# A change to a kernel

A Trainium2 kernel in Tile. Each change is traced through the code before it is run; then its result is given, and at the end why.

## The inputs

The reference program's inputs, by name, type and shape:

~~~text
x: float32 [4, 512, 512]
ctx_1024: float32 [4, 512, 256]
L0_xattn_Wq: float32 [128, 256]
L0_xattn_bq: float32 [128]
L0_xattn_Wk: float32 [128, 256]
L0_xattn_bk: float32 [128]
L0_ffn_ln1_w: float32 [512]
L0_ffn_ln2_w: float32 [512]
L0_ffn_wq: float32 [512, 2048]
L0_ffn_wk: float32 [512, 2048]
L0_ffn_wv: float32 [512, 2048]
L0_ffn_wo: float32 [2048, 512]
L0_ffn_gate_w: float32 [16, 512]
L0_ffn_eg_w: float32 [16, 352, 512]
L0_ffn_eu_w: float32 [16, 352, 512]
L0_ffn_ed_w: float32 [16, 512, 352]
L0_ffn_sg_w: float32 [704, 512]
L0_ffn_su_w: float32 [704, 512]
L0_ffn_sd_w: float32 [512, 704]
~~~

## The kernel

This version passes the check below. Parts that the changes do not touch are left out, as marked.

~~~python
import math
from contextlib import ExitStack
import concourse.bass as bass
import concourse.tile as tile
from concourse import mybir
from concourse.masks import make_identity
from concourse._compat import with_exitstack
F16 = mybir.dt.float16
F32 = mybir.dt.float32
I32 = mybir.dt.int32
U32 = mybir.dt.uint32
AF = mybir.ActivationFunctionType
ALU = mybir.AluOpType
AX = mybir.AxisListType
P = 128
B, S, D = 4, 512, 512
T = B * S
C = D // P
NT = S // P
CC = 256 // P
H, HD = 16, 128
G = 8
HG = H // G
GW = HG * HD
E, K, I = 16, 6, 352
SI = 704
# ... lines 27 to 39 stand in the diff
PS = 4096.0
GS = 8.0
LAG = 1
MLAG = 2
PSC = 1.0 / (HS * WS)
@with_exitstack
def xattn_moe_block_kernel(ctx: ExitStack, tc: tile.TileContext, x, ctxT, wqkx, bqk, ln1, ln2,
                           wqk, wv, wo, gate, ew0, ew1, ed, sgu, sd, out, stop=None):
    nc = tc.nc
    const = ctx.enter_context(tc.tile_pool(name="const", bufs=1))
    hpool = ctx.enter_context(tc.tile_pool(name="hpool", bufs=4))
    dram = ctx.enter_context(tc.tile_pool(name="dram", bufs=1, space=bass.MemoryType.DRAM))
    psum = ctx.enter_context(tc.tile_pool(name="psum", bufs=1, space=bass.MemoryType.PSUM))
    NB = dict(a=3, s=3, w=2)
    def bank(tag, name):
        return psum.tile([P, 512], F32, tag=tag, name=name, bufs=NB[tag])
    pin = tc.keep_in_program_order
    def split(hi, lo, src, scale):
        return (nc.scalar.activation(hi, src, AF.Copy, scale=scale),
                nc.vector.scalar_tensor_tensor(lo, src, scale, hi, ALU.mult, ALU.subtract))
    def split1(hi, lo, src, eng=nc.vector):
        nc.scalar.activation(hi, src, AF.Copy)
        eng.tensor_tensor(lo, src, hi, ALU.subtract)
    def mm3(o, terms, start=True, stop=True, hold=None):
        n = len(terms)
        for j, (lh, ll, rh, rl) in enumerate(terms):
            ins = nc.tensor.matmul(o, lh, rh, start=start and j == 0, stop=False)
            if hold and j == 0:
                after(ins, hold)
            nc.tensor.matmul(o, lh, rl, start=False, stop=False)
            ins = nc.tensor.matmul(o, ll, rh, start=False, stop=stop and j == n - 1)
        return ins
    def flip(o, i):
        return nc.sync.dma_start_transpose(out=o, in_=i)
    def after(ins, first):
        tc.add_manual_dep(ins.ins, first.ins.name,
                          mybir.DependencyInfo(mybir.DependencyClass.NoSync, mybir.DependencyReason.DATA),
                          reason="order on the queue")
    mhalf = const.tile([P, NT], F32, name="mhalf")
    nc.vector.memset(mhalf, -0.5)
    def rsqrt(o, v, eps):
        n = o.shape[1]
        nc.vector.tensor_scalar(o, v, eps, None, ALU.add)
        nc.gpsimd.tensor_tensor(o, o, mhalf[:, :n], ALU.pow)
    ident = const.tile([P, P], F32, name="ident")
    make_identity(nc, ident)
    tri = const.tile([P, P], F32, name="tri")
    nc.gpsimd.memset(tri, 1.0)
    nc.gpsimd.affine_select(out=tri, in_=tri, pattern=[[1, P]], compare_op=ALU.is_gt, fill=0.0,
                            base=0, channel_multiplier=-1)
    causal = const.tile([P, S], F32, name="causal")
    nc.vector.memset(causal, 0.0)
    nc.vector.tensor_scalar(causal[:, S - P:], tri, -1e9, None, ALU.mult)
    su = const.tile([P, P], F16, name="su")
    nc.vector.tensor_copy(su, tri)
    onesm = const.tile([P, P], F16, name="onesm")
    nc.vector.memset(onesm, 1.0)
    ioi = const.tile([P, E], I32, name="ioi")
    nc.gpsimd.iota(ioi, pattern=[[1, E]], base=0, channel_multiplier=0)
    ioe = const.tile([P, E], F32, name="ioe")
    nc.vector.tensor_copy(ioe, ioi)
# ... lines 101 to 120 stand in the diff
    slotu = const.tile([P, B * NT, K], U32, name="slotu")
    macc = const.tile([P, E], F16, name="macc0")
    nc.vector.memset(macc, 0.0)
    scat = []
# ... lines 125 to 131 stand in the diff
    actx = ctx.enter_context(ExitStack())
    ap_ = actx.enter_context(tc.tile_pool(name="ap", bufs=1, side="right", reuse_waits="tile"))
    at_ = actx.enter_context(tc.tile_pool(name="at", bufs=2, side="right", reuse_waits="tile"))
    asm = actx.enter_context(tc.tile_pool(name="asm", bufs=4, side="right", reuse_waits="tile"))
    stg = bpool("stg")
    wp = bpool("wp")
    wg = bpool("wg")
    hq = bpool("hq")
    vp = bpool("vp")
    he = bpool("he")
    ht = bpool("ht")
    bsm = bpool("bsm", 5)
    xp = bpool("xp")
    x2p = bpool("x2p", 1)
# ... lines 146 to 153 left out
    split(wxp[:, 0], wxp[:, 1], wx32, WS)
    bx = ap_.tile([P, 2], F32, name="bx")
    nc.sync.dma_start(bx, bqk)
    ln1b = ap_.tile([P, D], F32, name="ln1b")
    early_st = {}
    def xattn(b):
        ct32 = ctx_load(b) if b else ct0
        xt = (ap_ if b else x2p).tile([P, NT, D], F32, tag="xt" if b else "x2", name=f"xt{b}")
        nc.sync.dma_start(xt, x[b].rearrange("(t p) d -> p t d", p=P))
        if b == 0:
            nc.sync.dma_start(ln1b, ln1.partition_broadcast(P))
            for nm, src in (("wqk0", wqk[0]), ("wv0", wv[0])):
                t = vp.tile([P, NT, 2, GW], F16, tag="vt", name=f"{nm}_st")
                early_st[nm] = t.rearrange("p t a d -> p (t a d)").bitcast(F32)
                nc.sync.dma_start(early_st[nm], src)
        ctp = ap_.tile([P, 2, CC, S], F16, name="ctp")
        for j, ins in enumerate(split(ctp[:, 0], ctp[:, 1], ct32, HS)):
# ... lines 171 to 177 stand in the diff
            n = 1024 if dt is F16 else S
            if b:
                return at_.tile([P, n], dt, tag="h" if dt is F16 else "f", name=nm)
            i = used[nm] = used.get(nm, -1) + 1
            if nm in ("lx", "hd"):
                if i % 2 == 0:
# ... lines 184 to 190 stand in the diff
                    for nm in ("lnp", "ptp"))
        rs = asm.tile([P, NT], F32, name="rs4", bufs=2)
        nb = asm.tile([P, NT], F32, name="nb4", bufs=2)
        def stats():
            mv = asm.tile([P, NT, 2], F32, name="mvs", bufs=2)
            for m in range(NT):
                st = asm.tile([P, 6], F32, name="st")
                ins = nc.vector.bn_stats(st, xt[:, m, :])
                if b == 1 and m == 0:
                    after(ins, zz["hh", 0])
                nc.vector.bn_aggr(mv[:, m, :], st)
            zz["rs", b] = nc.vector.tensor_scalar(rs, mv[:, :, 1], 1e-5, 1.0 / (WS * WS), ALU.add, ALU.mult)
            nc.gpsimd.tensor_tensor(rs, rs, mhalf, ALU.pow)
            nc.vector.scalar_tensor_tensor(nb, mv[:, :, 0], -1.0, rs, ALU.mult, ALU.mult)
        def layer_norm(m):
            lx = tmp("lx", F32)
            nc.gpsimd.tensor_scalar(lx, xt[:, m, :], rs[:, m:m + 1], nb[:, m:m + 1], ALU.mult, ALU.add)
            lh, hi, lo = pair(tmp("lh", F16))
            nc.scalar.activation(hi, xt[:, m, :], AF.Identity, bias=nb[:, m:m + 1], scale=rs[:, m:m + 1])
            (nc.gpsimd if b or m > 1 else nc.vector).tensor_tensor(lo, lx, hi, ALU.subtract)
            flip(lnp[:, :, m * P:(m + 1) * P], lh)
# ... lines 212 to 216 left out
        for a in range(2):
            ps = bank("a", f"xq{b}_{a}")
            w0 = [a * CC * P + c * P for c in range(CC)]
            mm3(ps, [(wxp[:, 0, w0[c]:w0[c] + P], wxp[:, 1, w0[c]:w0[c] + P],
                      ctp[:, 0, c, :], ctp[:, 1, c, :]) for c in range(CC)],
                hold=zz["xm", 0, 3] if b == 1 and a >= 1 else None)
            t = ap_.tile([P, 2, S], F16, name=f"xqk{a}", bufs=2)
            qf = tmp("qf", F32)
            ins = nc.vector.tensor_scalar(qf, ps, PSC, bx[:, a:a + 1], ALU.mult, ALU.add)
            if b == 0:
                after(ins, zz["rs", 0])
            split1(t[:, 0], t[:, 1], qf)
            qk.append(t)
        if b == 0:
            after(nc.vector.tensor_scalar(ln1b, ln1b, HS, None, ALU.mult), zz["rs", 0])
        yield
        for m in range(NT):
            ml = slice(m * P, (m + 1) * P)
            if b:
# ... lines 236 to 238 left out
                yield
            ps = bank("s", f"en{b}_{m}")
            mm3(ps, [(qk[0][:, 0, ml], qk[0][:, 1, ml], qk[1][:, 0], qk[1][:, 1])])
            nm = asm.tile([P, 1], F32, name="nm")
            ins = nc.vector.tensor_reduce(nm, ps, AX.X, ALU.max, negate=True)
# ... lines 244 to 247 left out
            nc.scalar.activation(pm, ps, AF.Exp, bias=nm, accum_out=sm)
# ... lines 249 to 251 left out
            pn, hi, lo = pair(tmp("pn", F16))
            zz["sm", b] = split(hi, lo, pm, rc)
            zz["ptp", b] = flip(ptp[:, :, ml], pn)
            yield
        hT[b] = hpool.tile([P, 2 * C, S], F16, tag="hT", name=f"hT{b}")
        for t in range(NT):
            ps = bank("w", f"xm{b}_{t}")
            tl = slice(t * P, (t + 1) * P)
            xv = xt[:, t, :]
            zz["xm", b, t] = mm3(ps, [(lnp[:, c, tl], lnp[:, C + c, tl], ptp[:, c], ptp[:, C + c]) for c in range(C)])
            nc.vector.scalar_tensor_tensor(xv, ps, 1.0 / (WS * PS), xv, ALU.mult, ALU.add)
# ... lines 263 to 273 left out
            nc.vector.scalar_tensor_tensor(hu, xv, mv[:, 0:1], ln1b, ALU.subtract, ALU.mult)
            yield
# ... lines 276 to 282 left out
            yield
            hh, hi, lo = pair(tmp("hh", F16))
            zz["hh", b] = split(hi, lo, hu, r2[:, 1:2])[1]
            zz["hT", b] = flip(hT[b][:, :, tl], hh)
            yield
    if stop == "A":
        for b in range(B):
            for _ in xattn(b):
                pass
        return
    bg = [xattn(b) for b in range(B)]
    def step(b, n=1):
        for _ in range(n):
            next(bg[b], None)
    step(0, 99)
# ... lines 298 to 310 stand in the diff
    gtf = gtp.rearrange("p a c e -> p a (c e)")
    for j, ins in enumerate(split(gtf[:, 0], gtf[:, 1], g32, WS)):
        after(ins, zz["sm", 0][j])
    step(1, 1 + 2 * NT)
    shx = {}
    def shared_pool():
        actx.close()
        sp = ctx.enter_context(tc.tile_pool(name="sp", bufs=1, side="right", reuse_waits="tile"))
        shx["p"] = ctx.enter_context(tc.tile_pool(name="ac0", bufs=1, side="right", reuse_waits="tile"))
        shw = shx["w"] = sp.tile([P, 2, C * 2 * SI], F16, name="shw")
        sdw = shx["d"] = sp.tile([P, 2, 6 * D], F16, name="sdw")
        for j in range(0, C * 2 * SI, 1024):
            pieces.append((shw[:, :, j:min(j + 1024, C * 2 * SI)], sgu[:, j:min(j + 1024, C * 2 * SI)]))
        for j in range(0, 6 * D, 1024):
            pieces.append((sdw[:, :, j:j + 1024], sd[:, j:j + 1024]))
    def fetch(b, pool, tag, n, src, scr, nm):
        w = pool.tile([P, 2, n], F16, tag=tag, name=f"{nm}_{b}")
# ... lines 328 to 330 left out
        first = nm in early_st
        if first:
            st_ = early_st[nm]
        else:
            st_ = stg.tile([P, 1024], F32, tag="st", name=f"{nm}_st")
            ins = nc.sync.dma_start(st_[:, :n], src)
            if nm == "wqk1":
                after(ins, zz["hT", 0])
        for j, ins in enumerate(split(w[:, 0], w[:, 1], st_[:, :n], WS)):
            if first:
                after(ins, zz["sm", 0][j])
        ins = (nc.sync if nm == "wqk0" else nc.gpsimd).dma_start(scr, w.rearrange("p a n -> p (a n)"))
        if nm == "wqk0":
            after(ins, zz["ptp", 0])
# ... lines 345 to 347 left out
    def shared_weights():
        if loaded:
            dst, st_ = loaded.pop()
            for ins in split(dst[:, 0], dst[:, 1], st_, WS):
                pin(ins)
            if not pieces:
                nc.vector.tensor_copy(dst[SR:, 0, D:], dst[:SR, 1, D:])
        if pieces:
            dst, src = pieces.pop(0)
            n = src.shape[1]
            st_ = stg.tile([P, 1024], F32, tag="st", name="shst")[:, :n]
            pin(nc.gpsimd.dma_start(st_, src))
            loaded.append((dst, st_))
    def scatter(n):
# ... lines 362 to 369 stand in the diff
            n -= 1
    scats = []
    def route1(b, x2):
        ms = bsm.tile([P, NT], F32, name="rms")
        for t in range(NT):
            sq = xp.tile([P, D], F16, tag="h2", name="rsq", bufs=1)
            nc.scalar.activation(sq, x2[:, t, :], AF.Square, scale=1.0 / math.sqrt(D),
                                 accum_out=ms[:, t:t + 1])
        rr = bsm.tile([P, NT], F32, name="rrs")
        rsqrt(rr, ms, 1e-6)
        h2T[b] = hpool.tile([P, 2 * C, S], F16, tag="hT", name=f"h2T{b}")
        for t in range(NT):
            tt = b * NT + t
# ... lines 383 to 392 stand in the diff
            nc.gpsimd.tensor_tensor(x1t, x1t, x2[:, t, :], ALU.add)
            nc.gpsimd.dma_start(r_d[b][:, t, :], x1t)
    def route2(b):
        lg = bank("s", f"lg{b}")
        for t in range(NT):
            tl = slice(t * P, (t + 1) * P)
            n = 0
            for c in range(C):
                for a in range(2):
                    for e in range(2):
                        nc.tensor.matmul(lg[:, t * E:(t + 1) * E], h2T[b][:, a * C + c, tl], gtp[:, e, c, :],
                                         start=n == 0, stop=n == 15)
                        n += 1
        bs = slice(b * NT, (b + 1) * NT)
        lgv = lg[:, :NT * E].rearrange("p (t e) -> p t e", e=E)
        mx = rp.tile([P, NT], F32, name="gmx", bufs=1)
        nc.vector.tensor_reduce(mx, lgv, AX.X, ALU.max)
        pr = rp.tile([P, NT, E], F32, name="gpr", bufs=1)
        nc.vector.tensor_tensor(pr, lgv, mx.unsqueeze(2).to_broadcast([P, NT, E]), ALU.subtract)
        nc.scalar.activation(pr, pr, AF.Exp, scale=PSC)
        sm = rp.tile([P, NT], F32, name="gsm", bufs=1)
        nc.vector.tensor_reduce(sm, pr, AX.X, ALU.add)
        rc = rp.tile([P, NT], F32, name="grc", bufs=1)
        nc.vector.reciprocal(rc, sm)
        nc.vector.tensor_tensor(pr, pr, rc.unsqueeze(2).to_broadcast([P, NT, E]), ALU.mult)
        v8 = rp.tile([P, NT, 8], F32, name="v8", bufs=1)
        i8 = rp.tile([P, NT, 8], U32, name="i8", bufs=1)
# ... lines 420 to 422 left out
        sv = rp.tile([P, NT], F32, name="gsv", bufs=1)
        nc.vector.tensor_reduce(sv, v8[:, :, :K], AX.X, ALU.add)
        rv = rp.tile([P, NT], F32, name="grv", bufs=1)
        nc.vector.reciprocal(rv, sv)
        ix = rp.tile([P, NT, K], F32, name="ix", bufs=1)
        nc.vector.tensor_copy(ix, i8[:, :, :K])
        oh = rp.tile([P, NT * K, E], F32, name="oh", bufs=1)
        nc.vector.tensor_tensor(
            oh, ix.rearrange("p t k -> p (t k)").unsqueeze(2).to_broadcast([P, NT * K, E]),
            ioe.unsqueeze(1).to_broadcast([P, NT * K, E]), ALU.is_equal)
        mf = rp.tile([P, NT, E], F32, name="mf", bufs=1)
        nc.vector.tensor_reduce(mf, oh.rearrange("p (t k) e -> p t e k", k=K), AX.X, ALU.add)
        mm = rp.tile([P, NT, E], F16, name="mm", bufs=1)
        nc.vector.tensor_copy(mm, mf)
        cs = mf
        for sft in (1, 2, 4, 8):
            nx = rp.tile([P, NT, E], F32, name="rcs", bufs=2)
            nc.vector.tensor_copy(nx[:, :, :sft], cs[:, :, :sft])
            nc.gpsimd.tensor_tensor(nx[:, :, sft:], cs[:, :, sft:], cs[:, :, :E - sft], ALU.add)
            cs = nx
        nc.gpsimd.tensor_tensor(cs, cs, mf, ALU.mult)
        nc.gpsimd.tensor_tensor(pr, pr, rv.unsqueeze(2).to_broadcast([P, NT, E]), ALU.mult)
        zz[b] = oh, mm, cs, pr
    def route3(b):
        nonlocal macc
        oh, mm, cs, pr = zz[b]
        bs = slice(b * NT, (b + 1) * NT)
        rk = bank("s", f"rk{b}")
# ... lines 451 to 465 left out
        for dst, val in ((slot, rb), (cw, pr)):
# ... lines 467 to 477 left out
    def values(b, g):
# ... lines 479 to 481 left out
        for t2 in range(0, NT, 2):
            if t2:
                yield
            ps = bank("a", f"v{b}_{g}_{t2}").rearrange("p (t d) -> p t d", t=2)
# ... lines 486 to 490 left out
    def queries(b, h):
        hb = hT[b]
        wt = fetch(b, wp, "wqk", 1024, wqk[h], wqk_d[h], f"wqk{h}").rearrange("p l (a c d) -> p l a c d", a=2, c=C)
# ... lines 494 to 502 left out
        for a, ps in enumerate(pss):
# ... lines 504 to 506 left out
    def scores(b, h):
        qk = qks[b, h]
        pt = pts[b, h] = ht.tile([P, 2 * NT, S], F16, tag="pt", name="pt")
        for t in range(NT):
            w = (t + 1) * P
            tl = slice(t * P, w)
            if t == 2:
                ps = low
            else:
                ps = bank("s", f"sc{b}_{h}_{t}")
            if t == 0:
                low, ps = ps[:, P:], ps[:, :P]
# ... lines 519 to 521 left out
            nm = bsm.tile([P, 1], F32, name="bnm")
# ... lines 523 to 529 left out
            pn = he.tile([P, 2 * w], F16, tag=f"pn{t}", name=f"pn{t}")
# ... lines 531 to 545 left out
    def project(b, g):
# ... lines 547 to 551 left out
        for t in range(NT):
            tl = slice(t * P, (t + 1) * P)
            ps = bank("w", f"wo{b}_{g}_{t}")
# ... lines 555 to 560 left out
            accs[b] = pool.tile([P, NT, D], F32, tag="hT", name=f"acc{b}")
            nc.sync.dma_start(accs[b], r_d[b])
        return accs[b]
    SH = S // 2
    def gate_up(b, half, hid, tmp):
        shw = shx["w"]
        cl = slice(half * SH, (half + 1) * SH)
        hs = hid().rearrange("p (i a s) -> p i a s", i=6, a=2)
        for ic in range(6):
            R = P if ic < 5 else SR
            def proj(ps, a):
                o0 = ic * 8 * P + a * C * P
# ... lines 573 to 575 left out
            sg, hf = t[:, :SH], t[:, SH:]
            pg = bank("a", f"sg{b}_{half}_{ic}")[:, :SH]
            proj(pg, 0)
            nc.scalar.activation(sg[:R], pg[:R], AF.Silu, scale=PSC)
            if ic < 5:
                pu = bank("w", f"su{b}_{half}_{ic}")[:, :SH]
# ... lines 582 to 592 left out
    def shared_down(b, half, hs, last=False):
        sdw = shx["d"]
        acc = residual(b)
        for t in range(half * NT // 2, (half + 1) * NT // 2):
            tl = slice(t * P - half * SH, (t + 1) * P - half * SH)
            ps = bank("s", f"sy{b}_{t}")
            mm3(ps, [(hs[:, ic, 0, tl], hs[:, ic, 1, tl],
                      sdw[:, 0, ic * D:(ic + 1) * D], sdw[:, 1, ic * D:(ic + 1) * D]) for ic in range(5)], stop=False)
            nc.tensor.matmul(ps, hs[:, 5, 0, tl], sdw[:, 0, 5 * D:], start=False, stop=False)
            nc.tensor.matmul(ps, hs[:SR, 5, 1, tl], sdw[:SR, 0, 5 * D:], start=False, stop=True)
            nc.vector.scalar_tensor_tensor(acc[:, t], ps, 1.0 / (GS * WS), acc[:, t], ALU.mult, ALU.add)
            if last:
                store(b * NT + t, acc[:, t])
    def early():
        return (lambda: ht.tile([P, 2 * NT, S], F16, tag="pt", name="hs0").rearrange("p k s -> p (k s)")[:, :12 * SH],
                lambda: stg.tile([P, 1024], F32, tag="st", name="sg0")[:, :2 * SH])
    NH = B * H
    for n in range(NH + LAG):
        if n < NH:
            b, h = divmod(n, H)
            if h == 0:
                for j in range(1, b + 1):
                    step(j, 99)
                if b == B - 1:
                    shared_pool()
            parts = [queries(b, h)]
            if h % HG == 0:
                parts.append(values(b, h // HG))
# ... lines 621 to 624 left out
            for p in parts:
                for _ in p:
# ... lines 627 to 634 left out
        if 0 <= m < NH:
# ... lines 636 to 638 left out
                    project(b, 0)
                project(b, h // HG)
            if n == NH:
                hs0.append(gate_up(0, 1, *early()))
            if h == H - 1:
                route1(b, x2s[b])
                if stop == "B":
                    nc.sync.dma_start(out[b].rearrange("(t p) d -> p t d", p=P), x2s[b])
        if m >= H:
            b, h = divmod(m - H, H)
            if h == 3:
                route2(b)
            elif h == 4:
                route3(b)
            scatter(2)
            shared_weights()
        if n < NH:
            b, h = divmod(n, H)
            step(min(b + 1, B - 1), 2 if h < 10 else 1)
    if stop == "B":
        return
    for half in range(2):
        shared_down(0, half, hs0[half])
    bctx.close()
    st2 = ctx.enter_context(tc.tile_pool(name="st2", bufs=2, side="right", reuse_waits="tile"))
    def shared_up(b, half):
        return gate_up(b, half, lambda: st2.tile([P, 12 * SH], F16, name="hs"),
                       lambda: st2.tile([P, 2 * SH], F32, name="sgt"))
    def shared(b, half):
        shared_down(b, half, shared_up(b, half))
    route2(B - 1)
    route3(B - 1)
# ... lines 671 to 717 stand in the diff
    mt = ms1.tile([P, E], F32, name="mt")
    nc.vector.tensor_reduce(mt, gt, AX.X, ALU.add)
    cs = mt
    for sft in (1, 2, 4, 8):
        nx = ms1.tile([P, E], F32, name=f"cs{sft}")
        nc.vector.tensor_copy(nx[:, :sft], cs[:, :sft])
        nc.vector.tensor_tensor(nx[:, sft:], cs[:, sft:], cs[:, :E - sft], ALU.add)
        cs = nx
    tot = ms1.tile([1, 1], I32, name="tot")
    nc.vector.tensor_copy(tot, cs[0:1, E - 1:E])
    fl = ms1.tile([P, E], F32, name="fl")
    nc.vector.tensor_scalar(fl, cs, iop, None, ALU.is_le)
    ex = ms1.tile([P, 1], F32, name="ex")
    nc.vector.tensor_reduce(ex, fl, AX.X, ALU.add)
    nc.vector.tensor_tensor(fl, fl, mt, ALU.mult)
    eb = ms1.tile([P, 1], F32, name="eb")
    nc.vector.tensor_reduce(eb, fl, AX.X, ALU.add)
# ... lines 735 to 853 stand in the diff
            acc = residual(tt // NT)[:, tt % NT]
# ... lines 855 to 897 stand in the diff
def host_layout(i):
    import numpy as np
    f = {k: np.asarray(v) for k, v in i.items()}
    g = lambda n: f["L0_ffn_" + n]
    r = {}
    r["x"] = f["x"]
    r["ctxT"] = f["ctx_1024"].transpose(0, 2, 1).reshape(B, CC, P, S).transpose(0, 2, 1, 3)
    r["wqkx"] = np.stack([_pc(f["L0_xattn_Wq"].T, CC), _pc(f["L0_xattn_Wk"].T, CC)], 1)
    r["bqk"] = np.stack([f["L0_xattn_bq"], f["L0_xattn_bk"]], 1)
    r["ln1"] = g("ln1_w")
    r["ln2"] = g("ln2_w")
    r["wqk"] = np.stack([g(n).reshape(C, P, H, HD).transpose(2, 1, 0, 3) for n in ("wq", "wk")], 2)
    r["wv"] = g("wv").reshape(C, P, G, GW).transpose(2, 1, 0, 3)
    r["wo"] = g("wo").reshape(G, HG, P, D).transpose(0, 2, 1, 3)
# ... lines 912 to 919 stand in the diff
    cols = [w[:, :, j * P:(j + 1) * P].reshape(P, C * P) for j in range(5) for w in (sg, su)]
    cols.append(np.concatenate([sg[:, :, 5 * P:], su[:, :, 5 * P:]], 2).reshape(P, C * P))
    r["sgu"] = np.concatenate(cols, 1)
    r["sd"] = _pc(np.pad(g("sd_w").T, ((0, 6 * P - SI), (0, 0))), 6).reshape(P, 6 * D)
    return {k: np.ascontiguousarray(v) for k, v in r.items()}
_OUTS = [((B, S, D), "float32")]
def kernel(**inputs):
    import numpy as _np
    import concourse.bacc as _bacc
    import concourse.tile as _tile
    from concourse import mybir as _mybir
    from concourse.bass_utils import run_bass_kernel_spmd as _run
    nc = _bacc.Bacc("TRN2", target_bir_lowering=False, num_devices=1)
    arrays, args = {}, []
    for name, a in host_layout(inputs).items():
        arrays[f"in_{name}_dram"] = a
        args.append(nc.dram_tensor(f"in_{name}_dram", a.shape, _mybir.dt.from_np(a.dtype), kind="ExternalInput").ap())
    for i, (shape, dtype) in enumerate(_OUTS):
        dt = _mybir.dt.from_np(_np.dtype(dtype))
        args.append(nc.dram_tensor(f"out_{i}_dram", shape, dt, kind="ExternalOutput").ap())
# ... lines 940 to 943 left out
~~~

## The check

Each version is built for the chip and then run in the instruction-level simulator with its race detector on. The run must end, and the outputs must be finite and agree with the reference within bounds. A version can fail by a data race, a semaphore race, a deadlock, NaN or inf, wrong values, a read of memory that it has not written, or a refusal by the build. The simulator fills memory that was never written with NaN and refuses most reads of bytes that still belong to an earlier tile. Tile gives a tile its slot at its first write; tiles of one tag take their slots in the order in which the code first writes them, while other ready work may be reordered; a deadlock over slots is found when the kernel is built. The race detector takes semaphore waits and drains, with what follows from them, as order. Queue order serves between TensorE's matmuls and transposes, except in the row-tile case below; on another engine it does not order a compute instruction's write after an earlier compute instruction's read, whatever the distance. It also counts as data races, when nothing orders them, two engines on one PSUM bank and 32-partition quadrant, reads included; two matmuls from different row tiles of one tiling mode into one bank and quadrant; and two Pool instructions in which different Q7 cores both read or both write the same 16 partitions, the cores being counted from each operand's start partition. A wait on an engine's compute instruction covers its earlier compute instructions. Most reads of SBUF or PSUM bytes last written under another tensor's name are refused, padding included.

## Change 1, to the kernel above

~~~diff
--- before.py
+++ after.py
@@ -27,13 +27,14 @@
 G2 = 2 * I
 IP = 3 * P
 SR = SI - 5 * P
-SCAP = 6
-XN = 8
-ON = 61
 LB = T // P
-NS = E * SCAP
-XB = XN * P + 1
-YX = XB + NS * P
+CAP = 832
+FB = CAP // P
+HB = CAP - FB * P
+CUTS = (0, FB // 2 * P, CAP)
+CW = CAP - CUTS[1]
+ON = 60
+ROWS = E * T + 1
 WS = 256.0
 HS = 16.0
 VS = 64.0
@@ -101,20 +102,19 @@
     kp1 = const.tile([P, K], F32, name="kp1")
     nc.vector.tensor_scalar(kp1, ioe[:, :K], 1.0, None, ALU.add)
     ebase = const.tile([P, E], F32, name="ebase")
-    nc.vector.tensor_scalar(ebase, ioe, float(T), None, ALU.mult)
-    tokid = const.tile([P, B * NT], I32, name="tokid")
-    nc.gpsimd.iota(tokid, pattern=[[P, B * NT]], base=0, channel_multiplier=1)
+    nc.vector.tensor_scalar(ebase, ioe, float(T), 1.0, ALU.mult, ALU.add)
+    iopi = const.tile([P, 1], I32, name="iopi")
+    nc.gpsimd.iota(iopi, pattern=[[0, 1]], base=0, channel_multiplier=1)
     iop = const.tile([P, 1], F32, name="iop")
-    nc.vector.tensor_copy(iop, tokid[:, 0:1])
+    nc.vector.tensor_copy(iop, iopi)
     hid_d = [dram.tile([P, NT, D], F32, name=f"hid_d{b}") for b in range(B)]
     x1_d = [dram.tile([P, NT, D], F32, name=f"x1_d{b}") for b in range(B)]
     wqk_d = [dram.tile([P, 2048], F16, name=f"wqk_d{h}") for h in range(H)]
     wv_d = [dram.tile([P, 8 * GW], F16, name=f"wv_d{g}") for g in range(G)]
     wo_d = [dram.tile([P, 2 * HG * D], F16, name=f"wo_d{g}") for g in range(G)]
-    h2_d = dram.tile([T + 1, 2 * D], F16, name="h2_d")
+    xs_d = dram.tile([ROWS, 2 * D], F16, name="xs_d")
     r_d = [dram.tile([P, NT, D], F32, name=f"r_d{b}") for b in range(B)]
-    l_d = dram.tile([(E * LB + 1) * P, 1], I32, name="l_d")
-    y_d = dram.tile([YX + (ON - XN) * P, D], F32, name="y_d")
+    y_d = dram.tile([ROWS, D], F32, name="y_d")
     cw = const.tile([P, B * NT, K], F32, name="cw")
     tid = const.tile([P, B * NT, K], F32, name="tid")
     slot = const.tile([P, B * NT, K], F32, name="slot")
@@ -125,7 +125,9 @@
     zz = {}
     hT = [None] * B
     h2T = [None] * B
-    rp = ctx.enter_context(tc.tile_pool(name="rp", bufs=1))
+    rctx = ctx.enter_context(ExitStack())
+    rp = rctx.enter_context(tc.tile_pool(name="rp", bufs=1, reuse_waits="tile"))
+    h2ps = {}
     bctx = ctx.enter_context(ExitStack())
     def bpool(name, bufs=2):
         return bctx.enter_context(tc.tile_pool(name=name, bufs=bufs, reuse_waits="tile"))
@@ -171,7 +173,7 @@
             if b == 1:
                 after(ins, zz["sm", 0][j])
         spare = dict(pm=[(he, "pe3"), (xp, "h2"), (he, "pe3"), (xp, "x1t")],
-                     lx=[(wg, "wo")], pn=[(hq, "qk0"), (hq, "qk1")], lh=[(he, "pn3"), (xp, "h2p")])
+                     lx=[(wg, "wo")], pn=[(hq, "qk0"), (hq, "qk1")], lh=[(he, "pn3"), (rp, "h2p")])
         spare.update(hu=spare["pm"], qf=spare["pm"], hd=spare["lx"], hh=spare["lh"])
         used = {}
         def tmp(nm, dt):
@@ -184,7 +186,7 @@
                     used[nm, 0] = wg.tile([P, 1024], F32, tag="wo", name=nm)
                 return used[nm, 0][:, i % 2 * S:(i % 2 + 1) * S]
             pool, tag = spare[nm][i % len(spare[nm])]
-            return pool.tile([P, n], dt, tag=tag, name=nm, bufs=1 if tag in ("h2", "x1t") else None)
+            return pool.tile([P, n], dt, tag=tag, name=nm, bufs={"h2": 1, "x1t": 1, "h2p": 4}.get(tag))
         def pair(t):
             return t, t[:, :S], t[:, S:]
         lnp, ptp = ((ap_ if b else ht).tile([P, 2 * C, S], F16, tag=nm if b else "pt", name=f"{nm}{b}")
@@ -298,13 +300,9 @@
     ln2b = const.tile([P, D], F32, name="ln2b")
     nc.sync.dma_start(ln2b, ln2.partition_broadcast(P))
     after(nc.vector.tensor_scalar(ln2b, ln2b, HS, None, ALU.mult), zz["sm", 0][1])
-    dumi = xp.tile([P, E * LB + 1], I32, tag="x1t", name="dumi", bufs=1)
-    nc.vector.memset(dumi, T)
-    nc.gpsimd.dma_start(l_d.rearrange("(p n) o -> p (n o)", p=P), dumi)
-    zrow = const.tile([1, 2 * D], F16, name="zrow")
+    zrow = xp.tile([1, D], F32, tag="x1t", name="zrow", bufs=1)
     nc.vector.memset(zrow, 0.0)
-    nc.gpsimd.dma_start(h2_d[T:T + 1, :], zrow)
-    nc.gpsimd.dma_start(y_d[XN * P:XB, :], zrow.bitcast(F32))
+    nc.gpsimd.dma_start(y_d[0:1, :], zrow)
     g32 = const.tile([P, C * E], F32, name="g32")
     nc.sync.dma_start(g32, gate)
     gtp = const.tile([P, 2, C, E], F16, name="gtp")
@@ -362,8 +360,8 @@
         while scat and n:
             tt, k = scat.pop(0)
             ins = nc.gpsimd.indirect_dma_start(
-                out=l_d, out_offset=bass.IndirectOffsetOnAxis(ap=slotu[:, tt, k:k + 1], axis=0),
-                in_=tokid[:, tt:tt + 1], in_offset=None)
+                out=xs_d, out_offset=bass.IndirectOffsetOnAxis(ap=slotu[:, tt, k:k + 1], axis=0),
+                in_=h2ps[tt], in_offset=None)
             tc.declare_no_dep(ins.ins, group="scat", reason="the slots differ")
             tc.add_to_no_dep_group("scat", ins.ins)
             scats.append(ins)
@@ -383,10 +381,8 @@
             tl = slice(t * P, (t + 1) * P)
             h2 = xp.tile([P, D], F32, tag="h2", name="h2", bufs=1)
             nc.vector.scalar_tensor_tensor(h2, x2[:, t, :], rr[:, t:t + 1], ln2b, ALU.mult, ALU.mult)
-            h2p = xp.tile([P, 2 * D], F16, tag="h2p", name="h2p")
+            h2p = h2ps[tt] = rp.tile([P, 2 * D], F16, tag="h2p", name="h2p", bufs=4)
             split1(h2p[:, :D], h2p[:, D:], h2, nc.vector if b == B - 1 else nc.gpsimd)
-            q = nc.sync if b == B - 1 else nc.gpsimd
-            q.dma_start(h2_d[tt * P:(tt + 1) * P, :], h2p)
             zz["flip"] = flip(h2T[b][:, :, tl], h2p)
             x1t = xp.tile([P, D], F32, tag="x1t", name="x1t", bufs=1)
             nc.gpsimd.dma_start(x1t, x1_d[b][:, t, :])
@@ -671,47 +667,47 @@
     scatter(B * NT * K)
     for half in range(2):
         shared(1, half)
+    rctx.close()
+    xin = ctx.enter_context(tc.tile_pool(name="xin", bufs=3, reuse_waits="tile"))
     mw = ctx.enter_context(tc.tile_pool(name="mw", bufs=2, reuse_waits="tile"))
     mp = ctx.enter_context(tc.tile_pool(name="mp", bufs=2, reuse_waits="tile"))
     ms1 = ctx.enter_context(tc.tile_pool(name="ms1", bufs=1, reuse_waits="tile"))
-    NG = C * G2
-    def part(dst, src, first=False):
+    GA = G2 - HB
+    NA = C * GA
+    def part(dsts, src, n, first=False):
         st_ = mw.tile([P, IP * 4], F32, tag="est", name="est", bufs=3)
-        n = dst.shape[2]
         src(st_[:, :n])
-        for ins in split(dst[:, 0], dst[:, 1], st_[:, :n], WS):
-            if first:
-                pin(ins)
+        o = 0
+        for hi, lo in dsts:
+            w = math.prod(hi.shape[1:])
+            v = st_[:, o:o + w]
+            if len(hi.shape) == 3:
+                v = v.rearrange("p (a b) -> p a b", a=hi.shape[1])
+            for ins in split(hi, lo, v, WS):
+                if first:
+                    pin(ins)
+            o += w
     def weights(load, first=False):
-        wt = mw.tile([P, 2, NG], F16, name="wt")
+        wt = mw.tile([P, 2, NA], F16, name="wt")
+        wb = mw.tile([P, C, 2, HB], F16, name="wb")
         dt = mw.tile([P, 2, 3 * D], F16, name="dt")
         for j in range(2):
-            part(wt[:, :, j * G2 * 2:(j + 1) * G2 * 2], lambda o, j=j: load(o, (ew0, ew1)[j]), first)
-        part(dt, lambda o: load(o, ed), first)
-        return wt, dt
+            cl, ca = slice(j * 2, j * 2 + 2), slice(j * 2 * GA, (j + 1) * 2 * GA)
+            part([(wt[:, 0, ca], wt[:, 1, ca]), (wb[:, cl, 0], wb[:, cl, 1])],
+                 lambda o, j=j: load(o, (ew0, ew1)[j]), 2 * G2, first)
+        part([(dt[:, 0], dt[:, 1])], lambda o: load(o, ed), 3 * D, first)
+        return wt, wb, dt
     def static_weights(e):
         def load(dst, src):
             nc.sync.dma_start(dst, src[e * P:(e + 1) * P, :])
         return weights(load, e == 0)
-    lrows = l_d.rearrange("(r n) o -> r (n o)", n=P)
-    lt = ms1.tile([NS, P], I32, name="lt")
-    for e in range(E):
-        nc.sync.dma_start(lt[e * SCAP:(e + 1) * SCAP, :], lrows[e * LB:e * LB + SCAP, :])
-    ids = ms1.tile([P, NS], U32, name="ids")
-    def to_ids(dst, src, n, nm):
-        f = ms1.tile([P, P], F32, name=nm)
-        nc.vector.tensor_copy(f[:n], src)
-        ps = bank("s", nm + "p")
-        nc.tensor.transpose(ps[:, :n], f[:n], ident[:n, :n])
-        nc.vector.tensor_copy(dst, ps[:, :n])
-    to_ids(ids, lt, NS, "ltf")
     cps = bank("s", "cnt")
     nc.tensor.matmul(cps[:, :E], onesm, macc, start=True, stop=True)
     cnt = ms1.tile([P, E], F32, name="cnt")
     nc.vector.tensor_copy(cnt, cps[:, :E])
-    NL = LB - SCAP
+    NL = LB - FB
     thr = ms1.tile([P, NL], F32, name="thr")
-    nc.vector.tensor_scalar(thr, ioe[:, SCAP:], float(P), None, ALU.mult)
+    nc.vector.tensor_scalar(thr, ioe[:, FB:], float(P), float(CAP), ALU.mult, ALU.max)
     gt = ms1.tile([P, E, NL], F32, name="gt")
     nc.vector.tensor_tensor(gt, cnt.unsqueeze(2).to_broadcast([P, E, NL]),
                             thr.unsqueeze(1).to_broadcast([P, E, NL]), ALU.is_gt)
@@ -735,119 +731,141 @@
     ri = ms1.tile([P, 1], F32, name="ri")
     nc.vector.scalar_tensor_tensor(ri, ex, float(LB), iop, ALU.mult, ALU.add)
     nc.vector.tensor_tensor(ri, ri, eb, ALU.subtract)
-    nc.vector.tensor_scalar(ri, ri, float(SCAP), float(E * LB), ALU.add, ALU.min)
-    riu = ms1.tile([P, 1], U32, name="riu")
-    nc.vector.tensor_copy(riu, ri)
-    lo_ = ms1.tile([P, P], I32, name="lo_")
-    nc.gpsimd.indirect_dma_start(out=lo_, out_offset=None, in_=lrows,
-                                 in_offset=bass.IndirectOffsetOnAxis(ap=riu, axis=0))
-    oids = ms1.tile([P, P], U32, name="oids")
-    to_ids(oids, lo_, P, "lof")
+    nc.vector.tensor_scalar(ri, ri, float(FB), float(E * LB - 1), ALU.add, ALU.min)
     nc.vector.tensor_scalar(ex, ex, float(E - 1), None, ALU.min)
-    dg = ms1.tile([P, P], F16, name="dg")
-    nc.vector.tensor_scalar(dg, ident, ex, None, ALU.mult)
-    wps = bank("s", "wix")
-    nc.tensor.matmul(wps[:, :P], onesm, dg, start=True, stop=True)
-    wxf = ms1.tile([P, P], F32, name="wxf")
-    nc.vector.tensor_scalar(wxf, wps[:, :P], float(P), iop, ALU.mult, ALU.add)
-    wix = ms1.tile([P, P], U32, name="wix")
-    nc.vector.tensor_copy(wix, wxf)
+    def spread(v, base, nm):
+        dg = ms1.tile([P, P], F16, name=nm + "d")
+        nc.vector.tensor_scalar(dg, ident, v, None, ALU.mult)
+        wps = bank("s", nm + "p")
+        nc.tensor.matmul(wps[:, :P], onesm, dg, start=True, stop=True)
+        wf = ms1.tile([P, P], F32, name=nm + "f")
+        nc.vector.tensor_scalar(wf, wps[:, :P], float(P), iop, ALU.mult, ALU.add)
+        w = ms1.tile([P, P], U32, name=nm)
+        nc.vector.tensor_scalar(w, wf, base, None, ALU.add)
+        return w
+    wix = spread(ex, 0.0, "wix")
+    xix = spread(ri, 1.0, "xix")
+    xts = {}
+    def rows_in(e, h):
+        lo, hi = CUTS[h], CUTS[h + 1]
+        t = xts[e, h] = xin.tile([P, 2 * C, hi - lo], F16, tag="xT", name="xT")
+        flip(t, xs_d[1 + e * T + lo:1 + e * T + hi, :])
     nxt = static_weights(0)
+    rows_in(0, 0)
+    rows_in(0, 1)
     for half in range(2):
         shared(2, half)
-    adj = ms1.tile([P, E], F32, name="adj")
-    nc.vector.tensor_tensor(adj, cs, mt, ALU.subtract)
-    nc.vector.tensor_scalar(adj, adj, float(P), -float(SCAP * P), ALU.mult, ALU.add)
+    sf = slot.rearrange("p t k -> p (t k)")
+    shs = [P, B * NT * K]
+    rk = ms1.tile(shs, F32, name="rkk")
+    nc.vector.scalar_tensor_tensor(rk, tid.rearrange("p t k -> p (t k)"), -float(T), sf, ALU.mult, ALU.add)
+    nc.vector.tensor_scalar(rk, rk, float(CAP + 1), None, ALU.is_ge)
+    nc.vector.tensor_tensor(rk, rk, sf, ALU.mult)
     yru = ms1.tile([P, B * NT, K], U32, name="yru")
     yrc = ms1.tile([P, B * NT, K], U32, name="yrc")
-    for b in range(B):
-        sha = [P, NT * K, E]
-        sl = slice(b * NT, (b + 1) * NT)
-        tf = tid[:, sl].rearrange("p t k -> p (t k)")
-        oha = ms1.tile(sha, F32, name="oha")
-        nc.vector.tensor_tensor(oha, tf.unsqueeze(2).to_broadcast(sha), ioe.unsqueeze(1).to_broadcast(sha),
-                                ALU.is_equal)
-        nc.vector.tensor_tensor(oha, oha, adj.unsqueeze(1).to_broadcast(sha), ALU.mult)
-        bx = ms1.tile([P, NT * K], F32, name="bx")
-        nc.vector.tensor_reduce(bx, oha, AX.X, ALU.add)
-        rk = ms1.tile([P, NT * K], F32, name="rkk")
-        nc.vector.scalar_tensor_tensor(rk, tf, -float(T), slot[:, sl].rearrange("p t k -> p (t k)"),
-                                       ALU.mult, ALU.add)
-        ge = ms1.tile([P, NT * K], F32, name="ge")
-        nc.vector.tensor_scalar(ge, rk, float(SCAP * P), None, ALU.is_ge)
-        nc.vector.tensor_tensor(bx, bx, rk, ALU.add)
-        yr = ms1.tile([P, NT * K], F32, name="yr")
-        nc.vector.scalar_tensor_tensor(yr, tf, float(SCAP * P), rk, ALU.mult, ALU.add)
-        nc.vector.tensor_scalar(yr, yr, float(XB), None, ALU.add)
-        dv = ms1.tile([P, NT * K], F32, name="dv")
-        nc.vector.scalar_tensor_tensor(dv, bx, float(XN * P), yr, ALU.min, ALU.subtract)
-        nc.vector.tensor_tensor(dv, dv, ge, ALU.mult)
-        nc.vector.tensor_tensor(dv, dv, yr, ALU.add)
-        nc.vector.tensor_copy(yrc[:, sl].rearrange("p t k -> p (t k)"), dv)
-        nc.vector.scalar_tensor_tensor(ge, bx, float(XN * P), ge, ALU.is_ge, ALU.mult)
-        nc.vector.tensor_scalar(bx, bx, float(YX - 2 * XN * P), None, ALU.add)
-        nc.vector.tensor_tensor(bx, bx, ge, ALU.mult)
-        nc.vector.tensor_scalar(bx, bx, float(XN * P), None, ALU.add)
-        nc.vector.tensor_copy(yru[:, sl].rearrange("p t k -> p (t k)"), bx)
-    hns = []
-    for j in range(3):
-        t = ms1.tile([P, 2, IP], F16, name=f"hn{j}")
-        nc.vector.memset(t, 0.0)
-        hns.append(t)
+    nc.vector.tensor_copy(yru.rearrange("p t k -> p (t k)"), rk)
+    nc.vector.tensor_tensor(rk, sf, rk, ALU.subtract)
+    nc.vector.tensor_copy(yrc.rearrange("p t k -> p (t k)"), rk)
     RI = (P, P, I - 2 * P)
     pend = []
     count = [0]
-    def item(wt, dt, idx, row):
+    def gate_up_rows(wt, wb, xT, w, half):
         n = count[0]
         count[0] += 1
-        xg = mp.tile([P, 2 * D], F16, name="xg", bufs=4)
-        nc.gpsimd.indirect_dma_start(out=xg, out_offset=None, in_=h2_d,
-                                     in_offset=bass.IndirectOffsetOnAxis(ap=idx, axis=0))
-        xT = mp.tile([P, 2 * C, P], F16, name="xT", bufs=3)
-        flip(xT, xg)
-        pg = bank("a", f"g{n}")[:, :I]
-        pu = bank("w", f"u{n}")[:, :I]
+        xh, xl = [xT[:, c, :w] for c in range(C)], [xT[:, C + c, :w] for c in range(C)]
+        hT = mp.tile([P, 3, 2 * CW], F16, name="hT_e")
+        m = w - half
+        def cut(ic, R, hf):
+            nc.scalar.activation(hT[:R, ic, :w], hf, AF.Copy)
+            nc.vector.tensor_tensor(hT[:R, ic, w + half:2 * w], hf[:, :m], hT[:R, ic, :m], ALU.subtract)
+            if half:
+                nc.vector.tensor_tensor(hT[:R, ic, w:w + half], hf[:, m:], hT[:R, ic, m:w], ALU.subtract)
+        for ic in range(2):
+            pg = bank("a", f"g{n}_{ic}")[:, :w]
+            pu = bank("w", f"u{n}_{ic}")[:, :w]
+            for ps, o in ((pg, 2 * ic * P), (pu, (2 * ic + 1) * P)):
+                mm3(ps, [(wt[:, 0, c * GA + o:c * GA + o + P], wt[:, 1, c * GA + o:c * GA + o + P], xh[c], xl[c])
+                         for c in range(C)])
+            sg = mp.tile([P, CW], F32, name="sg")[:, :w]
+            nc.scalar.activation(sg, pg, AF.Silu, scale=PSC)
+            hf = mp.tile([P, CW], F32, name="hf")[:, :w]
+            nc.vector.scalar_tensor_tensor(hf, pu, GS * PSC, sg, ALU.mult, ALU.mult)
+            cut(ic, P, hf)
+        pa = bank("a", f"g{n}_2")[:, :w]
+        pb = bank("w", f"u{n}_2")[:, :w]
+        mm3(pa, [(wt[:, 0, c * GA + 4 * P:c * GA + 5 * P], wt[:, 1, c * GA + 4 * P:c * GA + 5 * P], xh[c], xl[c])
+                 for c in range(C)])
         for c in range(C):
-            for o, o0 in ((pg, c * G2), (pu, c * G2 + I)):
-                nc.tensor.matmul(o, xT[:, c], wt[:, 0, o0:o0 + I], start=c == 0, stop=False)
-                nc.tensor.matmul(o, xT[:, c], wt[:, 1, o0:o0 + I], start=False, stop=False)
-            for o, o0 in ((pg, c * G2), (pu, c * G2 + I)):
-                nc.tensor.matmul(o, xT[:, C + c], wt[:, 0, o0:o0 + I], start=False, stop=c == C - 1)
-        sg = mp.tile([P, I], F32, name="sg")
-        nc.scalar.activation(sg, pg, AF.Silu, scale=PSC)
-        hf = mp.tile([P, I], F32, name="hf")
-        nc.vector.scalar_tensor_tensor(hf, pu, GS * PSC, sg, ALU.mult, ALU.mult)
-        hn = hns[n % 3]
-        split1(hn[:, 0, :I], hn[:, 1, :I], hf)
-        hhT = mp.tile([P, 6, P], F16, name="hhT", bufs=3)
-        flip(hhT, hn.rearrange("p a d -> p (a d)"))
-        pend.append((n, hhT, dt, row))
-        down(MLAG)
-    def down(keep):
-        while len(pend) > keep:
-            n, hhT, dt, row = pend.pop(0)
-            ps = bank("s", f"y{n}")
-            mm3(ps, [(hhT[:R, ic], hhT[:R, 3 + ic], dt[:R, 0, ic * D:(ic + 1) * D], dt[:R, 1, ic * D:(ic + 1) * D])
-                     for ic, R in enumerate(RI)])
-            yt = mp.tile([P, D], F32, name="yt")
+            w2 = wb[:, c].rearrange("p a d -> p (a d)")
+            nc.tensor.matmul(pb, w2, xh[c], start=c == 0, stop=False)
+            nc.tensor.matmul(pb, w2, xl[c], start=False, stop=c == C - 1)
+        M, Q = P // 2, P // 4
+        hf = mp.tile([P, CW], F32, name="hf")[:, :w]
+        sa = mp.tile([P, CW], F32, name="sg")[:, :w]
+        nc.scalar.activation(sa[M:], pa[:M], AF.Silu, scale=PSC)
+        nc.vector.scalar_tensor_tensor(hf[:M], pa[M:], GS * PSC, sa[M:], ALU.mult, ALU.mult)
+        sb = mp.tile([P, D], F32, tag="sb", name="sb")[:, :w]
+        nc.scalar.activation(sb[:M], pb[M:], AF.Copy)
+        nc.vector.tensor_tensor(sb[:M], pb[:M], sb[:M], ALU.add)
+        nc.scalar.activation(sa[Q:M], sb[:Q], AF.Silu, scale=PSC)
+        nc.vector.scalar_tensor_tensor(hf[M:M + Q], sb[Q:M], GS * PSC, sa[Q:M], ALU.mult, ALU.mult)
+        cut(2, M + Q, hf[:M + Q])
+        return hT
+    def down_rows(dt, hT, lo, n, ll, put):
+        ps = bank("s", f"y{lo}")
+        yt = mp.tile([P, D], F32, name="yt")
+        if n == P:
+            mm3(ps, [(hT[:R, ic, lo:lo + P], hT[:R, ic, ll:ll + P],
+                      dt[:R, 0, ic * D:(ic + 1) * D], dt[:R, 1, ic * D:(ic + 1) * D]) for ic, R in enumerate(RI)])
             nc.scalar.activation(yt, ps, AF.Copy, scale=1.0 / (GS * WS))
-            nc.sync.dma_start(y_d[row:row + P, :], yt)
-    def extra_weights(o):
+        else:
+            for ic, R in enumerate(RI):
+                for a in range(2):
+                    nc.tensor.matmul(ps, hT[:R, ic, lo:lo + 2 * n], dt[:R, a, ic * D:(ic + 1) * D],
+                                     start=ic == a == 0, stop=ic == 2 and a == 1)
+            y2 = mp.tile([P, D], F32, tag="sb", name="y2")
+            nc.scalar.activation(y2[:n], ps[n:], AF.Copy, scale=1.0 / (GS * WS))
+            nc.vector.scalar_tensor_tensor(yt[:n], ps[:n], 1.0 / (GS * WS), y2[:n], ALU.mult, ALU.add)
+        put(yt[:n])
+    def flush():
+        while pend:
+            down_rows(*pend.pop(0))
+    def expert(wd, e):
+        wt, wb, dt = wd
+        def put(r):
+            return lambda yt: nc.sync.dma_start(y_d[r:r + yt.shape[0], :], yt)
+        for h in range(2):
+            w = CUTS[h + 1] - CUTS[h]
+            half = w % P
+            hT = gate_up_rows(wt, wb, xts.pop((e, h)), w, half)
+            flush()
+            for lo in range(0, w, P):
+                pend.append((dt, hT, lo, min(P, w - lo), w + half + lo, put(1 + e * T + CUTS[h] + lo)))
+            yield
+    def extra(o):
         def load(dst, src):
             nc.gpsimd.indirect_dma_start(out=dst, out_offset=None, in_=src,
                                          in_offset=bass.IndirectOffsetOnAxis(ap=wix[:, o:o + 1], axis=0))
-        return weights(load)
-    def extra(o, wd, row):
-        item(*wd, oids[:, o:o + 1], row)
+        wt, wb, dt = weights(load)
+        xg = mp.tile([P, 2 * D], F16, tag="yg", name="xg", bufs=3)
+        nc.gpsimd.indirect_dma_start(out=xg, out_offset=None, in_=xs_d,
+                                     in_offset=bass.IndirectOffsetOnAxis(ap=xix[:, o:o + 1], axis=0))
+        xT = xin.tile([P, 2 * C, P], F16, tag="xT", name="xTo")
+        flip(xT, xg)
+        hT = gate_up_rows(wt, wb, xT, P, 0)
+        def put(yt):
+            nc.gpsimd.indirect_dma_start(out=y_d, out_offset=bass.IndirectOffsetOnAxis(ap=xix[:, o:o + 1], axis=0),
+                                         in_=yt, in_offset=None)
+        down_rows(dt, hT, 0, P, P, put)
     gathered = []
     late = set(range(B * NT - NT // 2, B * NT))
     def gather(k, idx, rows, tts=range(B * NT)):
         for tt in tts:
-            yg = mp.tile([P, D], F32, name="yg", bufs=4)
+            yg = mp.tile([P, D], F32, tag="yg", name="yg", bufs=3)
             nc.gpsimd.indirect_dma_start(out=yg, out_offset=None, in_=y_d[:rows, :],
                                          in_offset=bass.IndirectOffsetOnAxis(ap=idx[:, tt, k:k + 1], axis=0))
             gathered.append((k, tt, yg))
-            add(3)
+            add(2)
     def add(keep):
         while len(gathered) > keep:
             k, tt, yg = gathered.pop(0)
@@ -855,43 +873,33 @@
             pin(nc.vector.scalar_tensor_tensor(acc, yg, cw[:, tt, k:k + 1], acc, ALU.mult, ALU.add))
             if k == K - 1 and tt not in late:
                 store(tt, acc)
-    work = []
     for e in range(E):
-        work.append((e, None))
-        if e * XN // (E - K) != (e + 1) * XN // (E - K) and e < E - K:
-            work.append((None, e * XN // (E - K)))
-    load = lambda e, o: static_weights(e) if o is None else extra_weights(o)
-    for i, (e, o) in enumerate(work):
         wd = nxt
-        for j in range(SCAP if o is None else 1):
-            if o is None:
-                n = e * SCAP + j
-                item(*wd, ids[:, n:n + 1], XB + n * P)
-            else:
-                extra(o, wd, o * P)
-            if j == 0 and i + 1 < len(work):
-                nxt = load(*work[i + 1])
-            if o is None and e > E - K and j >= MLAG:
-                gather(e - (E - K) - 1, yrc, XB + e * SCAP * P, range(4 * (j - MLAG), 4 * (j - MLAG) + 4))
+        for h, _ in enumerate(expert(wd, e)):
+            if e + 1 < E:
+                rows_in(e + 1, h)
+                if h == 0:
+                    nxt = static_weights(e + 1)
+            if e > E - K:
+                gather(e - (E - K) - 1, yrc, 1 + e * T, range(8 * h, 8 * h + 8))
     hs = shared_up(B - 1, 0)
-    down(0)
+    flush()
     add(0)
     shared_down(B - 1, 0, hs)
-    gather(K - 1, yrc, YX, range((B - 1) * NT))
+    gather(K - 1, yrc, ROWS, range((B - 1) * NT))
     add(0)
     hs = shared_up(B - 1, 1)
-    gather(K - 1, yrc, YX, range((B - 1) * NT, B * NT))
+    gather(K - 1, yrc, ROWS, range((B - 1) * NT, B * NT))
     add(0)
     shared_down(B - 1, 1, hs, last=True)
     late.clear()
     if stop is None or stop == "all":
         rv = nc.values_load(tot[0:1, 0:1], min_val=0, max_val=E * NL)
-        with tc.If(rv > XN):
-            for o in range(XN, ON):
-                extra(o, extra_weights(o), YX + (o - XN) * P)
-            down(0)
+        with tc.If(rv > 0):
+            for o in range(ON):
+                extra(o)
             for k in range(K):
-                gather(k, yru, YX + (ON - XN) * P)
+                gather(k, yru, ROWS)
             add(0)
 def _pc(a, n):
     return a.reshape(n, 128, -1).transpose(1, 0, 2)
@@ -912,8 +920,12 @@
     for n in ("wqk", "wv", "wo"):
         r[n] = r[n].reshape(r[n].shape[0], P, -1)
     r["gate"] = _pc(g("gate_w").T, C).reshape(P, C * E)
-    egu = np.concatenate([g("eg_w"), g("eu_w")], 1).transpose(0, 2, 1)
-    r["ew0"], r["ew1"] = egu.reshape(E, 2, 2, P, G2).transpose(1, 0, 3, 2, 4).reshape(2, E * P, 2 * G2)
+    eg, eu = g("eg_w"), g("eu_w")
+    cuts = (0, P, 2 * P, 2 * P + P // 2, I)
+    egu = np.concatenate([w[:, i:j] for i, j in zip(cuts, cuts[1:]) for w in (eg, eu)], 1).transpose(0, 2, 1)
+    egu = egu.reshape(E, 2, 2, P, G2).transpose(1, 0, 3, 2, 4)
+    r["ew0"], r["ew1"] = np.concatenate([egu[..., :G2 - 64].reshape(2, E * P, -1),
+                                         egu[..., G2 - 64:].reshape(2, E * P, -1)], 2)
     ed = np.pad(g("ed_w").transpose(0, 2, 1), ((0, 0), (0, IP - I), (0, 0)))
     r["ed"] = ed.reshape(E, 3, P, D).transpose(0, 2, 1, 3).reshape(E * P, 3 * D)
     sg, su = (_pc(g(n).T, C) for n in ("sg_w", "su_w"))
~~~

### Trace

**Step 1. The hunks in order.**
- Constants: `CAP = 832`, so `FB = 6`, `HB = 64`, `CUTS = (0, 384, 832)`, `CW = 448`, `ON = 60`, `ROWS = 16*2048+1 = 32769`.
- `ebase` gains 1. `tokid`, `l_d` and `h2_d` go. `xs_d` [32769, 1024] F16 and `y_d` [32769, 512] F32 come in.
- `rp` becomes a closable pool with tag `h2p`, 4 slots. The spare users of `h2p` move to it.
- The initialisation: `dumi` into `l_d` and the zero row of `h2_d` go. `y_d[0:1]` gets zeros.
- `scatter` writes whole `h2ps[tt]` rows into `xs_d`. `route1` drops its store to `h2_d`.
- The expert phase: `rctx.close()`, pool `xin`, new `weights`, `rows_in`, `gate_up_rows`, `down_rows`, `expert`, `extra`, and new `yru`/`yrc`.
- `host_layout` reorders the gate and up columns.

**Step 2. Slot numbers.** Slots are `e*T + 1 + rank`, if the left-out lines add `ebase` as before. `rk` is `slot - T*e`, that is rank+1, compared with `CAP+1 = 833`, so rank 832 and above overflow. `yrc = sf - rk*sf` becomes 0 for overflow, and row 0 of `y_d` is zero. `yru` is the complement. The largest row is 15*2048+2048 = 32768, inside `ROWS`. The numbering holds.

**Step 3. `h2p` slots against late scatters.** Batch 0 puts 24 entries in `scat` at m=20, and `scatter(2)` runs at m=20..31, twelve calls. At m=31 `route1(1)` stands before the last call, so two scatters are still unissued when the fourth `h2p` of batch 1 wants its slot. Is that a slot cycle? The last scatters need `slotu` from `route3(0)` and the old `h2p`, nothing of `route1(1)`, and they belong to the group "scat". Other ready work may move ahead of the blocked first write, so the slot can be freed. No cycle appears in the printed lines. Batch 3 gets the same at m=63, and `scatter(B*NT*K)` drains the rest before `rctx.close()`.

**Step 4. `rctx.close()` and later readers.** `slot`, `tid`, `cw` and `slotu` are in `const`. `macc` starts in `const` as `macc0`, but `route3` rebinds it in left-out lines and `cps` reads it after the close. Its pool cannot be seen, so this stays open and carries no verdict.

**Step 5. Weights layout.** Host cuts 0, 128, 256, 320, 352 give columns g128, u128, g128, u128, g64, u64, g32, u32, 704 in all. `GA = 640` takes the first six, and `wb` the last 64. Each `part` reads 1408 columns into an `est` of 1536: 1280 to `wt[:, a, ca]` and 128 to `wb[:, cl, a]` with shape [P,2,64]. `math` is imported. The widths agree.

**Step 6. `gate_up_rows`, third chunk.** `pa` rows 0-63 are gate and 64-127 up. `sa[M:]` and `pa[M:]` both start at partition 64 and write `hf[:64]`. `pb` holds high-weight products in 0-63 and low ones in 64-127. `sb[:64]` gets the low part by ScalarE, then VectorE adds `pb[:64]`, one PSUM input. `sb[32:64]` and `sa[32:64]` start in one quadrant and give `hf[64:96]`, rows 320..351, as `RI[2] = 96` wants. Each bank's VectorE read follows its ScalarE read through `sa` or `sb`.

**Step 7. `hT_e` columns.** For w=448, half=64: high in 0:448, low of the first 384 in 512:896, low of the tail in 448:512. `down_rows` for lo=0, 128, 256 uses ll=512, 640, 768. For lo=384, n=64 it takes 384:512, high rows in output 0-63 and low rows in 64-127, joined through `y2`. For w=384 the low part is 384:768. All inside `2*CW = 896`, and 448 fp32 fit one 2 KiB bank.

**Step 8. Life of tiles in the expert loop.** Two `hT_e` slots: `flush()` empties `pend` after each new `hT`, so the next trip finds one free. `static_weights(e+1)` comes after the h=0 flush, when `dt` of e-1 has been read. `xT` has three slots, with two filled before e=0 and one more after each popped use. `yg` holds at most three before `add(2)`. These close.

**Step 9. Overflow list.** Thresholds are max(768, 832)=832, then 896 and up to 1920. Six experts at 2048 rows give 60 blocks, which equals `ON`. `ri` is clipped to 255, exact in F16, so `xix` stops at 32768.

**Step 10. Who writes `xs_d` before `rows_in` reads it?** The new name can occur only in changed lines. Its one writer is `indirect_dma_start(out=xs_d, ... in_=h2ps[tt])`: 96 scatters of 128 rows, 12288 rows. `rows_in(e, h)` reads `xs_d[1 + e*T + lo:1 + e*T + hi, :]`, rows 1..384 and 385..832 of every expert, 16*832 = 13312 rows. Scattered rows of one expert fill its block from rank 0. Even with every expert filled first, at least 13312 - 12288 = 1024 of the rows read have no writer, on any input.

Was there a filler? The earlier version set `nc.vector.memset(dumi, T)` and sent it to `l_d`, so padding pointed at the zeroed row `h2_d[T]`. Both lines are removed. The only zero store left goes to `y_d[0:1, :]`. `xs_d` is its own DRAM tile and nothing clears it. So `flip(t, xs_d[...])` transposes never-written bytes, which the simulator holds as NaN, into `xT`.

**Step 11. How far does it spread?** A token is a moving column in the gate and up matmuls and an output partition in the down matmul, so the NaN stays in padding tokens. They pass through `Silu`, `hf`, `hT` and `put` into `y_d` rows that `yrc` never names. The final output could therefore be finite. The check, however, names a read of memory that the version has not written as a failure in itself, and the NaN also turns up in matmul, ScalarE and VectorE operands.

**Step 12. Remaining places.** Is the transpose legal? The source rows are 2-byte, 384 or 448 of them, both multiples of 16, and the destination is SBUF on SP, as the Trainium skill's DMA page asks. For gathers, k=e-11 names an expert no higher than e-1, whose second half was flushed at h=0; `y_d[:1+e*T]` covers it. `h2p` adds 8192 bytes in `rp`, and 4096 in `xp` and 2048 in `zrow` go; the total cannot be formed.

**Step 13. Weighing.** The certain fault is step 10: by count alone at least 1024 rows of `xs_d` are read unwritten, first met at or soon after the first expert whose count is below 832. `macc` is only an open question. The forecast is a failure as a read of never-written memory, possibly reported as NaN on the way. A pass remains possible only if reads of padding rows go unremarked.

Verdict before the run: it reads memory that it has not written, or goes out of bounds (chance of passing: 17 in 100).

### Result

The version produced NaN or inf.

~~~text
NonfiniteError: xs_d_135 has 36864 nan elements, 8.035714285714286%
~~~

## Trying a fix

Step 10 found it: the message's 36864 NaN elements are 36 rows of 1024, and 8.035714% makes the read 448 rows, so `rows_in(e, 1)` met an expert with 796 tokens. `xs_d` needs zeros before any scatter, up to rank 2047, since `extra` reads padding too.

~~~diff
--- before.py
+++ after.py
@@ -301,7 +301,9 @@
     nc.sync.dma_start(ln2b, ln2.partition_broadcast(P))
     after(nc.vector.tensor_scalar(ln2b, ln2b, HS, None, ALU.mult), zz["sm", 0][1])
-    zrow = xp.tile([1, D], F32, tag="x1t", name="zrow", bufs=1)
+    zrow = xp.tile([P, 2 * D], F16, tag="x1t", name="zrow", bufs=1)
     nc.vector.memset(zrow, 0.0)
-    nc.gpsimd.dma_start(y_d[0:1, :], zrow)
+    nc.gpsimd.dma_start(y_d[0:1, :], zrow[0:1, :].bitcast(F32))
+    for r in range(1, ROWS, P):
+        nc.sync.dma_start(xs_d[r:r + P, :], zrow)
     g32 = const.tile([P, C * E], F32, name="g32")
     nc.sync.dma_start(g32, gate)
~~~

The 256 stores cover rows 1 to 32768, and the scatters, whose group lifts order only among themselves, must wait for them, so every row read holds a token or zeros. `zrow` stays at 2048 bytes per partition, the size of its tag. New risks are the long fill before the scatters and the slot of `x1t`. The larger doubt is a fault hidden until now, such as `macc` after `rctx.close()` or the overflow branch. Chance of passing: 77 in 100.

The patched version passed the check.

The run confirms that the zero stores cure the fault: they write the padding instead of hiding its read. The patched version was not run on a chip. "met an expert with 796 tokens" is likely, since the message names neither instruction nor expert. The first scatters give up their freedom to start before the fill, which also covers rows that tokens later overwrite. Whether the run entered `tc.If(rv > 0)`, where `extra` reads padding, is not shown.

## Why change 1 failed

The rule that decides the case is the stated check's: the simulator holds memory that was never written as NaN, and most reads of it, this transposing DMA's included, fail, whether or not the value reaches the output. Before the change, padding indices led to one zeroed row. A block read at fixed capacity has no such stand-in.

On a chip, stale padding stays in its own matmul column and output partition, and lands in `y_d` rows that `yrc` does not name. By the code only the checker objects.

The trace in hindsight. The forecast was right about the failure and its cause; the verdict line named a read of unwritten memory, and the report came as NaN, as step 13 allowed. Step 10 decided it, and its count holds. The spread through later operands in step 11 was not run, since the check stopped at `xs_d`. In step 5, "Each `part` reads 1408 columns" is true only of the two gate and up loads: the third call, for `dt`, reads `3 * D`, which is 1536 columns and fills `est` exactly. The slip does not touch the cause.

Step 4 left `macc` open on left-out lines. The patched version does not touch it and passed, so no fault there showed in this check, though its pool stays unseen. Steps 2 and 3 also leaned on left-out lines, for the slot values and the filling of `scat`; the pass agrees with them but does not show those lines.

To carry over. When a scatter of token rows replaces an index list whose padding pointed at a zeroed row, count the rows written against the fixed capacity read, and look for the store that fills the difference.
